# A change to a kernel

A Trainium2 kernel in raw Bass for eight cores. Each change is traced through the code before it is run; then its result is given, and at the end why.

## The inputs

From the reference program:

~~~python
kernel_name = 'mk_seq_postln_d2_jaxref_1024_09e852'
~~~

The reference program's inputs, by name, type and shape, before any split over the cores:

~~~text
L0_attn_x: float32 [8, 2048, 1024]
L0_attn_wq: float32 [1024, 256]
L0_attn_bq: float32 [256]
L0_attn_wqc: float32 [256, 896]
L0_attn_bqc: float32 [896]
L0_attn_wqr: float32 [1024, 128]
L0_attn_bqr: float32 [128]
L0_attn_wkv: float32 [1024, 256]
L0_attn_bkv: float32 [256]
L0_attn_wkr: float32 [1024, 128]
L0_attn_bkr: float32 [128]
L0_attn_wkc: float32 [256, 896]
L0_attn_bkc: float32 [896]
L0_attn_wv: float32 [256, 1024]
L0_attn_bv: float32 [1024]
L0_attn_wo: float32 [1024, 1024]
L0_attn_bo: float32 [1024]
L0_ffn_Wg: float32 [1024, 32]
L0_ffn_W1: float32 [32, 1024, 512]
L0_ffn_W2: float32 [32, 512, 1024]
L0_ffn_W3: float32 [32, 1024, 512]
L0_ffn_Ws1: float32 [1024, 1024]
L0_ffn_Ws2: float32 [1024, 1024]
L0_ffn_Ws3: float32 [1024, 1024]
L1_attn_wq: float32 [64, 1024]
L1_attn_wk: float32 [64, 1024]
L1_attn_wv: float32 [64, 1024]
L1_attn_wo: float32 [1024, 64]
L1_ffn_w_gate: int32 [3072, 1024]
L1_ffn_w_up: int32 [3072, 1024]
L1_ffn_w_down: int32 [1024, 3072]
~~~

## The kernel

This version passes the check below. Parts that the changes do not touch are left out, as marked.

~~~python
import math
import numpy as np
import ml_dtypes
import concourse.bass as bass
import concourse.mybir as mybir
from concourse.bass import IndirectOffsetOnAxis
from concourse.bass_utils import run_bass_kernel_spmd
F32 = mybir.dt.float32
BF16 = mybir.dt.bfloat16
I32 = mybir.dt.int32
U32 = mybir.dt.uint32
U8 = mybir.dt.uint8
AF = mybir.ActivationFunctionType
ALU = mybir.AluOpType
AX = mybir.AxisListType
S = 2048
D = 1024
NCH = 4
EXP = 32
CAP = 384
NBLK = EXP * 3
INVQ = 1.0 / 127.0
LNEPS = 1e-5
BIG = 1 << 20
RSQRT_MAGIC = float(0x5F3759DF)
UNITS = [(c, dd) for c in range(NCH) for dd in range(8)]
FIRST = [0]
for _c, _dd in UNITS:
    FIRST.append(FIRST[-1] + 4 * (_c + 1))
NSTEP = FIRST[-1]
STEP = []
# ... lines 32 to 34 left out
MASKED = [0]
for _u, _c, _dd, _kb in STEP:
    MASKED.append(MASKED[-1] + (_kb >= 4 * _c))
DIRECT = tuple(e for e in range(EXP) if e % 4 != 3)
STAGED = tuple(e for e in range(EXP) if e not in DIRECT)
CASTS = [("sh", 0), ("sh", 1)] + [("ex", e) for e in STAGED]
SWI = [(0, 0), (0, 1), (1, 0), (1, 1)] + [(2 + e, None) for e in range(EXP)] \
    + [(34, 2), (34, 3), (35, 2), (35, 3)] + [(36 + f, c) for f in range(6) for c in range(NCH)]
HSLOT = {u: i % 2 for i, u in enumerate(SWI)}
BANK = {"b0": 0, "b1": 1, "b2": 2, "b3": 3, "b4": 4, "b5": 5, "f6": 6, "f7": 7,
        "p0": 0, "p1": 2, "d4": 4, "d5": 5}
def source(p):
    if p < 2:
        return "sh", p
    if p < 34:
        e = p - 2
        return ("direct", e) if e in DIRECT else ("ex", e)
    if p < 36:
        return "sh", p - 34
    return "ffn", p - 36
def weights_ready(p):
    if source(p)[0] == "direct":
        n = 2 if p >= 5 else 6
        return [("wd", p, i) for i in range(n)]
    return [("wl", p)]
LOADED = {}
_sum = {}
for _p in range(42):
# ... lines 63 to 65 left out
    _sum[_q] = (_a + 64, _b + 32) if _kind == "direct" else (_a + 16, _b + 16)
    LOADED[_p] = ("w13_" + _q,) + _sum[_q] + ("w2_" + _q,)
def row_load(i):
    return ("yl", i // 2, i % 2)
def norm_one(tiles):
    a, b, c, d = tiles
    q = a // 4
    out = []
    for t in tiles:
        out += [("op", t, 0), ("oa", t, 0), ("op", t, 1), ("oa", t, 1)]
    out += [("L1", q), ("L2", a), ("L3", a)]
    for t in tiles:
        out += [("tp", t, 0), ("te", t, 0), ("tp", t, 1)]
        if t < d:
# ... lines 80 to 85 left out
def attention_plan():
    extra = {}
    def put(pos, item):
        extra.setdefault(int(pos), []).append(item)
# ... lines 90 to 107 left out
    for c in range(3):
        items = norm_one([4 * c + t for t in range(4)])
        begin = FIRST[8 * (c + 1)] + 10
        end = NSTEP + 9 if c == 2 else FIRST[8 * (c + 2)] - 4
        for i, it in enumerate(items):
            put(begin + (end - begin) * i / len(items), it)
            if it == ("op", 7, 1):
                put(begin + (end - begin) * i / len(items), ("ly", 3))
    return extra
def build_sequence():
    seq = []
    for c in range(NCH):
        seq += [("A", c, m) for m in range(3)]
        if c:
            seq.append(("G7", c - 1))
        seq += [("A", c, m) for m in range(3, 6)]
        if c + 2 < NCH:
            seq.append(("lx", c + 2))
        if c == 1:
            seq += [("lwo",), ("cast", 0)]
        if c >= 2:
            seq.append(("B", c - 2))
        if c:
            seq += [("SQ", c - 1, i) for i in range(3)]
        seq += [("V", c, j) for j in range(8)]
        for i in range(16):
            if c and i < 13:
                seq.append(("SQ", c - 1, i + 3))
            if i < 14:
                seq.append(("C", c, i))
            if c:
                seq.append(("N", c - 1, i))
            if c and i == 8:
                seq.append(("NX", c - 1, 0))
        if c:
            seq.append(("NX", c - 1, 1))
        seq.append(("RP", c))
        if c:
            seq.append(("NM", c - 1))
    seq += [("G7", 3), ("ly", 0), ("cast", 1), ("ly", 1), ("ly", 2)]
    extra = attention_plan()
    for g in range(NSTEP + 12):
        if g < NSTEP:
            seq.append(("S", g))
        if 2 <= g < NSTEP + 2:
            seq.append(("X", g - 2))
        if g == NSTEP + 1:
            seq += [("wl", 0), ("lt", 0), ("lt", 1), ("wl", 1)]
        seq += extra.get(g, [])
    late = norm_one([12, 13, 14, 15])
    first = [it for it in late if it[0] in ("op", "oa", "L1")]
    rest = [it for it in late if it[0] not in ("op", "oa", "L1")]
    seq += first + [("lt", 2)] + weights_ready(2)
    swi = []
    units = SWI[:4]
    for i, (p, c) in enumerate(units):
        for m in range(4):
            swi.append(("gu", p, c, m))
            if i:
                q, b = units[i - 1]
                swi += [("dn", q, b, 2 * m), ("dn", q, b, 2 * m + 1)]
                if m == 3 and b == 1:
                    swi += weights_ready(q + 3)
            take = 5
            swi += rest[:take]
            del rest[:take]
            if (i, m) == (2, 0):
                swi += rest
                rest = []
                swi.append(("lt", 3))
            if (i, m) == (2, 2):
                swi += [("tabs",)] + [("gt", b) for b in range(4)]
            if i == 3 and m >= 1:
                swi.append(("tr", m - 1))
    seq += swi
    for e in range(EXP):
        for m in range(4):
            seq.append(("eg", e, m))
            if (e, m) == (0, 0):
                seq += [("gt", b) for b in range(4, 11)]
            if e == 0:
                seq += [("dn", 1, 1, 2 * m), ("dn", 1, 1, 2 * m + 1)]
                if m == 3:
                    seq += weights_ready(4)
            elif m < 3:
                seq += [("ed", e - 1, 2 * m), ("ed", e - 1, 2 * m + 1), ("sc", 3 * (e - 1) + m)]
            if e + 1 < EXP and m < 3:
                b = 3 * (e + 1) + m
                seq.append(("tr", b))
                if b + 8 < NBLK:
                    seq.append(("gt", b + 8))
            if e and m == 2:
                seq += weights_ready(e + 4)
            if source(e + 3)[0] == "direct" and e >= 2 and m < 2:
                seq += [("wd", e + 3, 2 * m + 2), ("wd", e + 3, 2 * m + 3)]
    units = SWI[36:40]
    for i, (p, c) in enumerate(units):
        for m in range(4):
            seq.append(("gu", p, c, m))
            if i == 0:
                if m < 3:
                    seq += [("ed", 31, 2 * m), ("ed", 31, 2 * m + 1), ("sc", 93 + m)]
                    if m == 2:
                        seq.append(("wl", 36))
                else:
                    seq += [("wl1",), ("yl", 0, 0), ("yl", 0, 1), ("yl", 1, 0)]
            else:
                q, b = units[i - 1]
                seq += [("dn", q, b, 2 * m), ("dn", q, b, 2 * m + 1)]
                if m == 3 and b == 3 and q == 34:
                    seq.append(("wl", 37))
                for tt in {(1, 2): (0, 1), (1, 3): (2, 3)}.get((i, m), (m + 4,) if i == 2 else ()):
                    for hh in range(2):
                        seq += [("cb", tt, hh), row_load(2 * tt + hh + 3)]
                if q == 35:
                    seq += [row_load(16 + 2 * m + 3), row_load(16 + 2 * m + 4)]
                if i == 1 and m == 3 or i == 2 and m == 3:
                    seq.append(("MS", 2, i - 1, 0, 4))
                if i >= 2:
                    seq += [("M2", 4 * (i - 2) + m), ("t2", 4 * (i - 2) + m)]
                if i == 3:
                    seq.append(("kv", m))
    seq.append(("MS", 2, 2, 0, 4))
    for t in range(4):
        for hh in range(2):
            seq.append(("dn", 35, 3, 2 * t + hh))
            if 2 * (12 + t) + hh + 3 < 32:
                seq.append(row_load(2 * (12 + t) + hh + 3))
        seq += [("M2", 8 + t), ("t2", 8 + t), ("kv", 4 + t)]
    seq += [("wl", 38), ("MS", 2, 3, 0, 4), ("Q", 0), ("M2", 12), ("Q", 1), ("kv", 8), ("t2", 12),
            ("M2", 13), ("kv", 9), ("t2", 13), ("M2", 14), ("kv", 10), ("kv", 11), ("Q", 2), ("t2", 14),
            ("M2", 15), ("kv", 12), ("kv", 13), ("t2", 15), ("kv", 14), ("kv", 15), ("Q", 3), ("en",)]
    def third(c):
        return [("cx", c)] + [("ou", 4 * c + t, hf) for t in range(4) for hf in range(2)] \
            + [("MS", 3, c, 0, 4)]
    def back(c):
        return [it for t in range(4) for it in (("N2", 4 * c + t), ("t3", 4 * c + t))]
    seq += third(0) + back(0)
    units = SWI[40:]
    for i, (p, c) in enumerate(units):
        pieces = third(c + 1) + back(c + 1) if p == 36 and c < 3 else []
        for m in range(4):
            seq.append(("gu", p, c, m))
            seq += pieces[5 * m:5 * m + 5 if m < 3 else None]
            if i:
                q, b = units[i - 1]
                seq += [("dn", q, b, 2 * m), ("dn", q, b, 2 * m + 1)]
                if q == 41 and m == 3:
                    seq += [("MS", 4, b, 0, 4)] + [("Z", 4 * b + t) for t in range(4)]
                if m == 3 and b == 3 and q + 3 < 42:
                    seq.append(("wl", q + 3))
    for t in range(4):
        seq += [("dn", 41, 3, 2 * t), ("dn", 41, 3, 2 * t + 1)]
        if t == 1:
            seq += [("MS", 4, 3, 0, 2), ("Z", 12), ("Z", 13)]
        if t > 1:
            seq += [("MS", 4, 3, t, t + 1), ("Z", 12 + t)]
    return seq
SEQ = build_sequence()
class SelfSem:
    def __init__(self, eng, handle):
        self.eng = eng
        self.handle = handle
        self.n = 0
    def mark(self, instr):
        self.n += 1
        return instr.then_inc(self.handle, 1)
    def wait(self):
        self.eng.wait_ge(self.handle, self.n)
class Kern:
    def __init__(self):
        nc = bass.Bass("TRN2", target_bir_lowering=False)
        self.nc = nc
        self.sems = {}
        self.filled = {}
        self.taken = {}
        self.done = {}
        d = {}
        def din(name, shape, dt=F32):
            d[name] = nc.dram_tensor(name, shape, dt, kind="ExternalInput").ap()
        def dmid(name, shape, dt):
            return nc.dram_tensor(name, shape, dt, kind="Internal").ap()
# ... lines 290 to 311 left out
        self.out_d = nc.dram_tensor("y_out", [S, D], F32, kind="ExternalOutput").ap()
        def sb(name, shape, dt):
            return nc.alloc_sbuf_tensor(name, shape, dt).ap()
        self.psum = nc.alloc_psum_tensor("psum", [128, 4096], F32).ap()
# ... lines 316 to 345 left out
        self.scr = sb("scratch", [128, 206336], U8)
        self.memory()
    def at(self, off, elems, dt):
        size = 2 if dt == BF16 else 4
        return self.scr[:, off:off + elems * size].bitcast(dt)
    def memory(self):
# ... lines 352 to 358 left out
        self.xt = [h(23552 + 8192 * i, 4096).rearrange("p (k n) -> p k n", k=8) for i in range(2)]
        self.lat = {"kv": h(39936, 1024).rearrange("p (k n) -> p k n", k=2),
                    "q": h(41984, 1024).rearrange("p (k n) -> p k n", k=2)}
        self.bv_b = f(44032, 1024)
# ... lines 363 to 371 left out
        self.E = [h(180224 + 2048 * i, 1024).rearrange("p (i n) -> p i n", i=2) for i in range(3)]
        self.cx = [f(186368 + 2048 * i, 512) for i in range(2)]
        self.rb = [f(190464 + 2048 * i, 512) for i in range(2)]
        self.xb = [h(194560 + 2048 * i, 1024) for i in range(2)]
# ... lines 376 to 381 left out
        self.ones8 = f(205824, 128)[0:8, :]
        self.xT = h(81920, 16 * 1024).rearrange("p (t k n) -> p t k n", t=16, k=8)
        w13 = (114688, 139264, 65536)
        w2 = (131072, 155648, 163840)
        self.w13f = [h(o, 8192) for o in w13]
        self.w2f = [h(o, 4096) for o in w2]
        self.w13 = [w.rearrange("p (g k n) -> p g k n", g=2, k=8) for w in self.w13f]
        self.w2 = [w.rearrange("p (k n) -> p k n", k=4) for w in self.w2f]
        self.h = [h(172032 + 4096 * i, 2048).rearrange("p (k n) -> p k n", k=4) for i in range(2)]
# ... lines 391 to 399 left out
        self.l1wo = h(199680, 1024)[0:64, :]
        self.kv = h(201728, 2048).rearrange("p (t n) -> p t n", t=16)
        self.Q = h(180224, 2048)[0:64, :].rearrange("p (c n) -> p c n", c=4)
        self.l1c = h(184320, 2048)[0:64, :].rearrange("p (c n) -> p c n", c=4)
        self.en = h(188416, 64)[0:64, :]
    def __getitem__(self, name):
        if name not in self.sems:
            self.sems[name] = self.nc.alloc_semaphore(name=name)
        return self.sems[name]
    def bank(self, slot, n=1):
        b = BANK[slot]
        return self.psum[:, b * 512:(b + n) * 512]
    def take(self, slot, key):
        n = self.taken.get(slot, 0)
        self.taken[slot] = n + 1
        self.filled[key] = (slot, n + 1)
        return n, self["free_" + slot], self["full_" + slot]
    def stat(self, tt):
        o, r = 80 * (tt // 4 % 2), tt % 4
        s = self.st
        return s[:, o + 12 * r:o + 12 * r + 12], s[:, o + 68 + r:o + 69 + r], s[:, o + 72 + r:o + 73 + r]
    def use(self, key):
        slot, n = self.filled[key]
        return self["full_" + slot], n, self["free_" + slot], slot
def swi_last(p):
    if 2 <= p < 34:
        return ("ed", p - 2, 5)
    return ("dn", p, 1 if p < 2 else 3, 7)
def combined(i):
    tt, hf = i // 2, i % 2
    return ("cb", tt, hf) if tt < 8 else ("dn", 35, tt // 4, 2 * (tt % 4) + hf)
def fslot(i):
    return "f6" if i % 2 == 0 else "f7"
def norm_slot(tt, i):
    return "f7" if tt < 12 else fslot(i)
def context_bank(K, u, i):
    b = 4 + (2 * u + i) % 3
    return K.psum[:, b * 512:(b + 1) * 512]
# ... lines 438 to 443 left out
    slot = "b%d" % ((28 * c + m) % 6)
    n, free, full = K.take(slot, ("A", c, m))
# ... lines 446 to 448 left out
        mm = t.matmul(K.bank(slot), K.wA[:, m, k, :], x[:, k, :], start=(k == 0), stop=(k == 7))
    mm.then_inc(full, 1)
def pe_value(K, t, c, j):
    tt, hf = j // 2, j % 2
    if c == 0 and j == 0:
        t.wait_ge(K["wv"], 16)
    if j == 0:
        full, n, evacuated, slot = K.use(("A", c, 1))
        t.wait_ge(evacuated, n)
    slot = "b%d" % ((28 * c + 6 + j) % 6)
    n, free, full = K.take(slot, ("V", c, j))
# ... lines 460 to 462 left out
        mm = t.matmul(K.bank(slot), K.lat["kv"][:, k, tt * 128:(tt + 1) * 128],
                      K.wv[:, k, hf * 512:(hf + 1) * 512], start=(k == 0), stop=(k == 1))
    mm.then_inc(full, 1)
def pe_content(K, t, c, i):
# ... lines 467 to 471 left out
    if i == 7:
        full, n, evacuated, slot = K.use(("A", c, 3))
        t.wait_ge(evacuated, n)
    slot = "b%d" % ((28 * c + 14 + i) % 6)
    n, free, full = K.take(slot, ("C", c, i))
# ... lines 477 to 480 left out
        mm = t.matmul(K.bank(slot), K.wc[nm][:, k, m * 128:(m + 1) * 128], src[:, k, :],
                      start=(k == 0), stop=(k == 1))
    mm.then_inc(full, 1)
def pe_norms(K, t, c, i):
    slot = "f6" if i < 8 and c < 3 else "f7"
    if i % 8 == 0:
        n, free, full = K.take(slot, ("N", c, i // 8))
# ... lines 488 to 493 left out
    mm = t.matmul(K.bank(slot)[0:8, :], K.sel[:, dd * 8:(dd + 1) * 8], K.sq[i % 4],
                  start=(dd == 0), stop=(dd == 7))
    if dd == 7:
        mm.then_inc(K["full_" + slot], 1)
    else:
        mm.then_inc(K["sqmm"], 1)
def pe_bound(K, t, c):
    slot = "f6" if c < 2 else "f7"
    n, free, full = K.take(slot, ("B", c))
    t.wait_ge(free, n)
    t.wait_ge(K["diag"], c + 1)
    t.matmul(K.bank(slot)[:, 0:8], K.ones8, K.diag8, start=True, stop=True).then_inc(full, 1)
# ... lines 506 to 517 left out
        mm = t.matmul(ps[:, i, 128 * j:512],
                      K.k[po:po + 64, kb // 4, dd, (kb % 4) * 128:(kb % 4 + 1) * 128],
                      K.q[po:po + 64, c, dd, 128 * j:512], start=True, stop=True)
    mm.then_inc(K["score"], 1)
def pe_head(K, t, g, i):
    u, c, dd, kb = STEP[g]
    j = max(kb - 4 * c, 0)
    return t.matmul(context_bank(K, u, i)[:, 128 * j:512], K.v[:, kb, dd, 64 * i:64 * i + 128],
                    K.E[g % 3][:, i, 128 * j:512], start=(kb == 0), stop=(kb == 4 * c + 3))
# ... lines 527 to 552 left out
    slot = norm_slot(tt, hf)
    n, free, full = K.take(slot, ("op", tt, hf))
    t.wait_ge(free, n)
    for k in range(8):
        mm = t.matmul(K.bank(slot), K.q[:, c, k, r * 128:(r + 1) * 128],
                      K.wo[:, k, hf * 512:(hf + 1) * 512], start=(k == 0), stop=(k == 7))
    mm.then_inc(full, 1)
def pe_transpose32(K, t, tt, hf):
    slot = norm_slot(tt, hf)
    n, free, full = K.take(slot, ("tp", tt, hf))
    t.wait_ge(free, n)
    if hf == 0:
        t.wait_ge(K["yn1"], tt + 1)
    for j in range(4):
        k = 4 * hf + j
        mm = t.transpose(K.bank(slot)[:, j * 128:(j + 1) * 128], K.y[:, tt, k * 128:(k + 1) * 128],
                         K.identf)
    mm.then_inc(full, 1)
def pe_router(K, t, tt):
    slot = norm_slot(tt, tt)
    n, free, full = K.take(slot, ("rt", tt))
    t.wait_ge(free, n)
    for hf in range(2):
        f, m, evacuated, s = K.use(("tp", tt, hf))
        t.wait_ge(evacuated, m)
    for k in range(8):
        mm = t.matmul(K.bank(slot)[:, 0:32], K.xtf[:, k, :], K.wg[:, k * 32:(k + 1) * 32],
                      start=(k == 0), stop=(k == 7))
    mm.then_inc(full, 1)
def pe_prefix(K, t, c):
    slot = norm_slot(4 * c, 0)
    n, free, full = K.take(slot, ("pf", c))
    t.wait_ge(free, n)
    t.wait_ge(K["M"], c + 1)
    for r in range(4):
        o = K.bank(slot)[:, r * 32:(r + 1) * 32]
        mm = t.matmul(o, K.upper, K.M[:, r * 32:(r + 1) * 32], start=True, stop=False)
        for s in range(r):
            mm = t.matmul(o, K.allone, K.M[:, s * 32:(s + 1) * 32], start=False, stop=False)
        mm = t.matmul(o, K.allone, K.mrun, start=False, stop=True)
    mm.then_inc(full, 1)
def act_proj(K, a, c, m):
    full, n, free, slot = K.use(("A", c, m))
# ... lines 596 to 607 left out
def act_content(K, a, c, i):
    nm, m = ("k", i) if i < 7 else ("q", i - 7)
    full, n, free, slot = K.use(("C", c, i))
    a.wait_ge(full, n)
    dst = K.k[:, c, m, :] if nm == "k" else K.q[:, c, m, :]
    b = K.bkc if nm == "k" else K.bqc
    a.activation(dst, K.bank(slot), AF.Gelu, bias=b[:, m:m + 1]).then_inc(free, 1)
def act_rope_gelu(K, a, c):
    a.wait_ge(K["roped"], 2 * c + 2)
    a.activation(K.q[:, c, 7, :], K.rope["q"], AF.Gelu).then_inc(K["g7"], 1)
    a.activation(K.k[:, c, 7, :], K.rope["k"], AF.Gelu).then_inc(K["g7"], 1)
def act_exp(K, a, g):
    u, c, dd, kb = STEP[g]
    a.wait_ge(K["score"], g + 1)
    if dd == 0 and kb == 0:
        full, n, copied, slot = K.use(("B", c))
        a.wait_ge(copied, n)
    if g >= 3:
        a.wait_ge(K["ctx"], g - 2)
    j = max(kb - 4 * c, 0)
    ps = K.psum[:, (g % 2) * 1024:(g % 2 + 1) * 1024].rearrange("p (i n) -> p i n", i=2)
    a.activation(K.E[g % 3][:, :, 128 * j:512], ps[:, :, 128 * j:512], AF.Exp,
                 bias=K.negmb[:, c * 8 + dd:c * 8 + dd + 1], scale=0.125).then_inc(K["exp"], 1)
# ... lines 631 to 644 left out
def act_route(K, a, c):
    a.wait_ge(K["rsub"], c + 1)
    a.activation(K.sub, K.sub, AF.Exp)
    a.activation(K.t4, K.t4, AF.Exp).then_inc(K["rexp"], 1)
def rsqrt(K, v, own, x, half, r, a):
    bits = r.bitcast(I32)
    v.tensor_scalar(half, x, -0.5, None, ALU.mult)
# ... lines 652 to 662 left out
def dve_value(K, v, c, j):
    tt, hf = 4 * c + j // 2, j % 2
    full, n, free, slot = K.use(("V", c, j))
    if c == 0 and j == 0:
        v.wait_ge(K["bias"], 64)
    v.wait_ge(full, n)
    dst = K.v[:, tt, 4 * hf:4 * hf + 4, :].rearrange("p d (b n) -> p d b n", b=3)[:, :, 0:3:2, :]
    v.tensor_tensor(dst, K.bank(slot).rearrange("p (d i n) -> p d i n", d=4, i=2),
                    K.bv_b[:, hf * 512:(hf + 1) * 512].rearrange("p (d i n) -> p d i n", d=4, i=2),
                    ALU.add).then_inc(free, 1)
def dve_rope(K, v, own, c):
    for i, nm in enumerate("qk"):
        x, r = K.rope[nm], K.rot[nm]
        v.wait_ge(K["rot" + nm], 32 * (c + 1))
        if i == 0:
            v.wait_ge(K["cs%d" % (c % 2)], 32 * (c // 2 + 1))
        v.tensor_tensor(r, r, K.sin[c % 2], ALU.mult)
        own.mark(v.tensor_tensor(x, x, K.cos[c % 2], ALU.mult))
        own.wait()
        v.tensor_tensor(x, x, r, ALU.add).then_inc(K["roped"], 1)
# ... lines 683 to 685 left out
        full, n, free, slot = K.use(("C", c, dd + (7 if i < 8 else 0)))
# ... lines 687 to 691 left out
        full, n, free, slot = K.use(("N", freed // 16, freed % 16 // 8))
# ... lines 693 to 697 left out
def dve_norm_max(K, v, own, c, i):
    full, n, free, slot = K.use(("N", c, i))
    v.wait_ge(full, n)
    v.reduce_max(K.nrm8[:, 4 * i + c:4 * i + c + 1], K.bank(slot)[0:8, :], axis=AX.X).then_inc(free, 1)
    v.wait_ge(free, n)
def dve_bound(K, v, own, c):
# ... lines 704 to 716 left out
    own.wait()
    v.tensor_scalar(K.diag8, K.ident8, K.nr[:, 5:6], None, ALU.mult).then_inc(K["diag"], 1)
def dve_negmb(K, v, c):
    full, n, free, slot = K.use(("B", c))
    v.wait_ge(full, n)
    v.tensor_copy(K.negmb[:, c * 8:(c + 1) * 8], K.bank(slot)[:, 0:8]).then_inc(free, 1)
def dve_mask(K, v, g):
    u, c, dd, kb = STEP[g]
    j = kb - 4 * c
    e = K.E[g % 3][:, :, 128 * j:128 * j + 128]
    v.wait_ge(K["exp"], g + 1)
    v.tensor_tensor(e, e, K.tri.rearrange("p (i n) -> p i n", i=2), ALU.mult).then_inc(K["msk"], 1)
def dve_evac(K, v, u, i):
    cx, p = K.cx[u % 2], 64 * i
    if i:
        v.wait_ge(K["ctx"], FIRST[u + 1])
        if u >= 2:
            v.wait_ge(K["nrm"], u - 1)
    else:
        v.wait_ge(K["lns"], 2 * u + 1)
    v.tensor_copy(cx[p:p + 64, :], context_bank(K, u, i)[p:p + 64, :]).then_inc(K["cxe"], 1)
def dve_norm(K, v, u):
    c, dd = UNITS[u]
    v.wait_ge(K["rcp"], u + 1)
    v.wait_ge(K["cxe"], 2 * u + 2)
    v.tensor_tensor(K.q[:, c, dd, :], K.cx[u % 2], K.rb[u % 2], ALU.mult).then_inc(K["nrm"], 1)
def dve_half_stats(K, v, tt, hf):
    s = K.stat(tt)[0]
    v.bn_stats(s[:, 6 * hf:6 * hf + 6], K.y[:, tt, hf * 512:(hf + 1) * 512]).then_inc(K["st"], 1)
    K.done["st"] = K.done.get("st", 0) + 1
    K.done["st", tt] = K.done["st"]
def dve_outproj(K, v, tt, hf):
    full, n, free, slot = K.use(("op", tt, hf))
    if hf == 0:
        v.wait_ge(K["yx%d" % (tt // 4)], 16)
    v.wait_ge(full, n)
    y = K.y[:, tt, hf * 512:(hf + 1) * 512]
    v.tensor_tensor(y, y, K.bank(slot), ALU.add).then_inc(free, 1)
    v.wait_ge(free, n)
    dve_half_stats(K, v, tt, hf)
def dve_stats(K, v, own, norm, c, lo, hi):
    o = 80 * (c % 2)
    col = lambda f, k=1: K.st[:, o + f + lo * k:o + f + hi * k]
    v.wait_ge(K["st"], K.done["st", 4 * c + hi - 1])
    mv = K.st[:, o + 48:o + 56].rearrange("p (t k) -> p t k", k=2)
    for t in range(lo, hi):
        op = v.bn_aggr(mv[:, t, :], K.st[:, o + 12 * t:o + 12 * t + 12])
    own.mark(op)
    own.wait()
    mean = mv[:, lo:hi, 0:1].rearrange("p t o -> p (t o)")
    own.mark(v.tensor_scalar(col(56), mv[:, lo:hi, 1:2].rearrange("p t o -> p (t o)"), LNEPS, None, ALU.add))
    own.wait()
    rsqrt(K, v, own, col(56), col(60), col(68), col(64))
    v.scalar_tensor_tensor(col(72), mean, -1.0, col(68), ALU.mult, ALU.mult).then_inc(K["rstd%d" % norm], 1)
    K.done["rstd%d" % norm] = K.done.get("rstd%d" % norm, 0) + 1
    for t in range(lo, hi):
        K.done["rstd%d" % norm, 4 * c + t] = K.done["rstd%d" % norm]
def dve_norm1_row(K, v, tt):
    _, rstd, shift = K.stat(tt)
    v.wait_ge(K["rstd1"], K.done["rstd1", tt])
    if tt >= 2:
        v.wait_ge(K["xn%d" % (tt % 2)], 16 * (tt // 2))
    v.tensor_scalar(K.xb[tt % 2], K.y[:, tt, :], rstd, shift, ALU.mult, ALU.add).then_inc(K["xb1"], 1)
def dve_norm1_y(K, v, tt):
    _, rstd, shift = K.stat(tt)
    v.wait_ge(K["xb1"], tt + 1)
    y = K.y[:, tt, :]
    v.tensor_scalar(y, y, rstd, shift, ALU.mult, ALU.add).then_inc(K["yn1"], 1)
def dve_transpose32(K, v, tt, hf):
    full, n, free, slot = K.use(("tp", tt, hf))
    v.wait_ge(full, n)
    if tt and hf == 0:
        v.wait_ge(K["xtb"], tt)
        if tt % 4 == 0:
            v.wait_ge(K["slot"], tt // 4)
    v.tensor_copy(K.xtf[:, 4 * hf:4 * hf + 4, :],
                  K.bank(slot).rearrange("p (k n) -> p k n", k=4)).then_inc(free, 1)
def dve_row_t(K, v, tt):
    for hf in range(2):
        full, n, free, slot = K.use(("tp", tt, hf))
        v.wait_ge(free, n)
    if tt:
        v.wait_ge(K["x1s"], 16 * tt)
    v.tensor_copy(K.xtb, K.xtf).then_inc(K["xtb"], 1)
def dve_logits(K, v, tt):
    full, n, free, slot = K.use(("rt", tt))
    v.wait_ge(full, n)
    v.tensor_copy(K.lgc[:, (tt % 4) * 32:(tt % 4) * 32 + 32], K.bank(slot)[:, 0:32]).then_inc(free, 1)
def dve_choose(K, v, own, c):
    for r in range(4):
        full, n, free, slot = K.use(("rt", 4 * c + r))
# ... lines 808 to 836 left out
def dve_slots(K, v, own, c):
    full, n, free, slot = K.use(("pf", c))
# ... lines 839 to 846 left out
    if c < 3:
        own.mark(v.reduce_sum(K.mtot.rearrange("p (e o) -> p e o", o=1),
                              K.M.rearrange("p (t e) -> p e t", t=4), axis=AX.X))
    own.wait()
    if c < 3:
        own.mark(v.tensor_tensor(K.mrun, K.mrun, K.mtot, ALU.add))
    own.mark(v.tensor_scalar(K.jj, K.pos, 128.0, None, ALU.is_ge))
    own.mark(v.tensor_scalar(K.rk, K.pos, float(CAP), float(BIG), ALU.is_ge, ALU.mult))
    own.wait()
    own.mark(v.scalar_tensor_tensor(K.jj, K.pos, 256.0, K.jj, ALU.is_ge, ALU.add))
    own.mark(v.scalar_tensor_tensor(K.rk, K.pos, float(NBLK), K.rk, ALU.mult, ALU.add))
    own.wait()
    own.mark(v.scalar_tensor_tensor(K.rk, K.ixf, 3.0, K.rk, ALU.mult, ALU.add))
    own.wait()
    own.mark(v.scalar_tensor_tensor(K.rk, K.jj, float(1 - 128 * NBLK), K.rk, ALU.mult, ALU.add))
    own.wait()
    v.wait_ge(K["rexp"], c + 1)
    own.mark(v.reduce_sum(K.se.rearrange("p (t o) -> p t o", o=1),
                          K.sub.rearrange("p (t e) -> p t e", t=4), axis=AX.X))
    v.tensor_copy(K.sidx[:, c * 16:(c + 1) * 16], K.rk)
    own.wait()
    own.mark(v.reciprocal(K.se, K.se))
    own.wait()
    pw = K.payload.bitcast(F32).rearrange("p (t r w) -> p t r w", t=16, r=4)
    v.tensor_tensor(pw[:, 4 * c:4 * c + 4, :, 2:3].rearrange("p t r o -> p t (r o)"),
                    K.t4.rearrange("p (t r) -> p t r", t=4),
                    K.se.rearrange("p (t o) -> p t o", o=1).broadcast_to([128, 4, 4]),
                    ALU.mult).then_inc(K["slot"], 1)
def pe_gate_up(K, t, p, c, m):
    s = p % 3
    if m == 0:
        t.wait_ge(K[LOADED[p][0]], LOADED[p][1])
        if (p, c) in ((0, 0), (0, 1), (34, 2), (34, 3)):
            t.wait_ge(K["x1l%d" % c], 16)
        if p == 36:
            for tt in (4 * c + 2, 4 * c + 3):
                full, n, evacuated, slot = K.use(("t3", tt))
                t.wait_ge(evacuated, n)
    slot = "p%d" % (m % 2)
    n, free, full = K.take(slot, ("gu", p, c, m))
    if n:
        t.wait_ge(free, n)
    for g in range(2):
        o = K.bank(slot, 2)[:, g * 512:(g + 1) * 512].rearrange("p (t n) -> p t n", t=4)
        for k in range(8):
            mm = t.matmul(o, K.w13[s][:, g, k, m * 128:(m + 1) * 128], K.xT[:, 4 * c:4 * c + 4, k, :],
                          start=(k == 0), stop=(k == 7))
    mm.then_inc(full, 1)
def pe_down(K, t, p, c, j):
    s, hb = p % 3, K.h[HSLOT[p, c]]
    r, hf = j // 2, j % 2
    if j == 0:
        t.wait_ge(K[LOADED[p][3]], LOADED[p][2])
        full, n, multiplied, slot = K.use(("gu", p, c, 2))
        t.wait_ge(multiplied, n)
        full, n, multiplied, slot = K.use(("gu", p, c, 3))
        t.wait_ge(multiplied, n)
    slot = "d%d" % (4 + hf)
    n, free, full = K.take(slot, ("dn", p, c, j))
    if n:
        t.wait_ge(free, n)
    for k in range(4):
        mm = t.matmul(K.bank(slot), hb[:, k, r * 128:(r + 1) * 128],
                      K.w2[s][:, k, hf * 512:(hf + 1) * 512], start=(k == 0), stop=(k == 3 and p != 35))
    if p == 35:
        i = 8 * c + j
        t.wait_ge(K["yr%d" % (i % 3)], 16 * (i // 3 + 1))
        for k in range(4):
            mm = t.matmul(K.bank(slot), K.identb, K.yr[i % 3][:, k, :], start=False, stop=(k == 3))
    mm.then_inc(full, 1)
def pe_expert_gate_up(K, t, e, m):
    p = e + 2
    s = p % 3
    if m == 0:
        t.wait_ge(K[LOADED[p][0]], LOADED[p][1])
        for b in (3 * e + 1, 3 * e + 2):
            full, n, evacuated, slot = K.use(("tr", b))
            t.wait_ge(evacuated, n)
    slot = "p%d" % (m % 2)
    n, free, full = K.take(slot, ("eg", e, m))
    t.wait_ge(free, n)
    for g in range(2):
        o = K.bank(slot, 2)[:, g * 512:g * 512 + CAP]
        for k in range(8):
            mm = t.matmul(o, K.w13[s][:, g, k, m * 128:(m + 1) * 128], K.xe[e % 2][:, k, :],
                          start=(k == 0), stop=(k == 7))
    mm.then_inc(full, 1)
def pe_expert_down(K, t, e, j):
    s, hb = (e + 2) % 3, K.h[HSLOT[e + 2, None]]
    r, hf = j // 2, j % 2
    if j == 0:
        t.wait_ge(K[LOADED[e + 2][3]], LOADED[e + 2][2])
        full, n, multiplied, slot = K.use(("eg", e, 2))
        t.wait_ge(multiplied, n)
        full, n, multiplied, slot = K.use(("eg", e, 3))
        t.wait_ge(multiplied, n)
    slot = "d%d" % (4 + hf)
    n, free, full = K.take(slot, ("ed", e, j))
    t.wait_ge(free, n)
    for k in range(4):
        mm = t.matmul(K.bank(slot), hb[:, k, r * 128:(r + 1) * 128],
                      K.w2[s][:, k, hf * 512:(hf + 1) * 512], start=(k == 0), stop=(k == 3))
    mm.then_inc(full, 1)
def pe_rows(K, t, b):
    slot = fslot(b)
    n, free, full = K.take(slot, ("tr", b))
    t.wait_ge(free, n)
    t.wait_ge(K["xg%d" % (b % 8)], 16 * (b // 8 + 1))
    for k in range(8):
        mm = t.transpose(K.bank(slot).bitcast(BF16)[:, k * 128:(k + 1) * 128],
                         K.xg[b % 8][:, k * 128:(k + 1) * 128], K.identb)
    mm.then_inc(full, 1)
def pe_combine(K, t, tt, hf):
    slot, i = fslot(hf), 2 * tt + hf
    n, free, full = K.take(slot, ("cb", tt, hf))
    t.wait_ge(free, n)
    t.wait_ge(K["yr%d" % (i % 3)], 16 * (i // 3 + 1))
    for r in range(4):
        mm = t.matmul(K.bank(slot), K.identb, K.yr[i % 3][:, r, :], start=(r == 0), stop=(r == 3))
    mm.then_inc(full, 1)
def pe_rows_back(K, t, tt, norm):
    slot = fslot(tt)
    n, free, full = K.take(slot, ("t%d" % norm, tt))
    t.wait_ge(free, n)
    t.wait_ge(K["row%d" % norm], tt + 1)
    for k in range(8):
        mm = t.transpose(K.bank(slot).bitcast(BF16)[:, k * 128:(k + 1) * 128],
                         K.xb2[tt % 2][:, k * 128:(k + 1) * 128], K.identb)
    mm.then_inc(full, 1)
def pe_keyval(K, t, tt):
    slot = fslot(tt)
    n, free, full = K.take(slot, ("kv", tt))
    t.wait_ge(free, n)
    f, m, evacuated, s = K.use(("t2", tt))
    t.wait_ge(evacuated, m)
    if tt == 0:
        t.wait_ge(K["l1w"], 48)
    for k in range(8):
        mm = t.matmul(K.bank(slot)[:, 0:128], K.xT[:, tt, k, :], K.l1wkv[:, k, :],
                      start=(k == 0), stop=(k == 7))
    mm.then_inc(full, 1)
def pe_query(K, t, c):
    slot = "d%d" % (4 + c % 2)
    n, free, full = K.take(slot, ("Q", c))
    t.wait_ge(free, n)
    for tt in (4 * c + 2, 4 * c + 3):
        f, m, evacuated, s = K.use(("t2", tt))
        t.wait_ge(evacuated, m)
    o = K.bank(slot)[0:64, :].rearrange("p (t n) -> p t n", t=4)
    for k in range(8):
        mm = t.matmul(o, K.l1wq[:, k, :], K.xT[:, 4 * c:4 * c + 4, k, :], start=(k == 0), stop=(k == 7))
    mm.then_inc(full, 1)
def pe_energy(K, t):
    n, free, full = K.take("p0", ("en",))
    t.wait_ge(free, n)
    for tt in (14, 15):
        f, m, evacuated, s = K.use(("kv", tt))
        t.wait_ge(evacuated, m)
    for tt in range(16):
        mm = t.matmul(K.bank("p0")[0:64, 0:64], K.kv[:, tt, 0:64], K.kv[:, tt, 64:128],
                      start=(tt == 0), stop=(tt == 15))
    mm.then_inc(full, 1)
def pe_linear_context(K, t, c):
    slot = fslot(c)
    n, free, full = K.take(slot, ("cx", c))
    t.wait_ge(free, n)
    f, m, evacuated, s = K.use(("Q", c))
    t.wait_ge(evacuated, m)
    f, m, evacuated, s = K.use(("en",))
    t.wait_ge(evacuated, m)
    t.matmul(K.bank(slot)[0:64, :], K.en, K.Q[:, c, :], start=True, stop=True).then_inc(full, 1)
def pe_linear_out(K, t, tt, hf):
    slot = "d%d" % (4 + hf)
    n, free, full = K.take(slot, ("ou", tt, hf))
    t.wait_ge(free, n)
    f, m, evacuated, s = K.use(("cx", tt // 4))
    t.wait_ge(evacuated, m)
    t.matmul(K.bank(slot), K.l1c[:, tt // 4, (tt % 4) * 128:(tt % 4 + 1) * 128],
             K.l1wo[:, hf * 512:(hf + 1) * 512], start=True, stop=True).then_inc(full, 1)
def act_gate(K, a, p, c, m):
    full, n, free, slot = K.use(("gu", p, c, m))
    a.wait_ge(full, n)
    a.activation(K.h[HSLOT[p, c]][:, m, :], K.bank(slot), AF.Silu,
                 scale=INVQ if p >= 36 else 1.0).then_inc(K["silu"], 1)
def act_expert_gate(K, a, e, m):
    full, n, free, slot = K.use(("eg", e, m))
    a.wait_ge(full, n)
    a.activation(K.h[HSLOT[e + 2, None]][:, m, 0:CAP], K.bank(slot)[:, 0:CAP],
                 AF.Silu).then_inc(K["silu"], 1)
def act_rows(K, a, b):
    full, n, free, slot = K.use(("tr", b))
    a.wait_ge(full, n)
    a.copy(K.xe[(b // 3) % 2][:, :, (b % 3) * 128:(b % 3 + 1) * 128],
           K.bank(slot).bitcast(BF16).rearrange("p (k n) -> p k n", k=8)).then_inc(free, 1)
# ... lines 1041 to 1044 left out
    full, n, free, slot = K.use(("ed", e, j))
# ... lines 1046 to 1053 left out
def act_norm_y(K, a, tt, norm):
    _, rstd, shift = K.stat(tt)
    a.wait_ge(K["row%d" % norm], tt + 1)
    y = K.y[:, tt, :]
    a.activation(y, y, AF.Identity, bias=shift, scale=rstd).then_inc(K["yn%d" % norm], 1)
def act_rows_back(K, a, tt, norm):
    full, n, free, slot = K.use(("t%d" % norm, tt))
    a.wait_ge(full, n)
    a.copy(K.xT[:, tt, :, :],
           K.bank(slot).bitcast(BF16).rearrange("p (k n) -> p k n", k=8)).then_inc(free, 1)
def act_keyval(K, a, tt):
    full, n, free, slot = K.use(("kv", tt))
    a.wait_ge(full, n)
    a.copy(K.kv[:, tt, :], K.bank(slot)[:, 0:128]).then_inc(free, 1)
def act_query(K, a, c):
    full, n, free, slot = K.use(("Q", c))
    a.wait_ge(full, n)
    a.activation(K.Q[:, c, :], K.bank(slot)[0:64, :], AF.Copy,
                 scale=math.sqrt(3.0) / 8.0).then_inc(free, 1)
def act_linear_context(K, a, c):
    full, n, free, slot = K.use(("cx", c))
    a.wait_ge(full, n)
    a.copy(K.l1c[:, c, :], K.bank(slot)[0:64, :]).then_inc(free, 1)
def act_final(K, a, tt):
    _, rstd, shift = K.stat(tt)
    a.wait_ge(K["rstd4"], K.done["rstd4", tt])
    y = K.y[:, tt, 512:1024]
    a.activation(y, y, AF.Identity, bias=shift, scale=rstd).then_inc(K["outa"], 1)
def silu_count(u, m):
    return 4 * SWI.index(u) + m + 1
def dve_up(K, v, p, c, m):
    full, n, free, slot = K.use(("gu", p, c, m))
    v.wait_ge(K["silu"], silu_count((p, c), m))
    hb = K.h[HSLOT[p, c]][:, m, :]
    v.tensor_tensor(hb, hb, K.bank(slot, 2)[:, 512:1024], ALU.mult).then_inc(free, 1)
def dve_down(K, v, p, c, j):
    full, n, free, slot = K.use(("dn", p, c, j))
    tt, hf = 4 * c + j // 2, j % 2
# ... lines 1092 to 1117 left out
def dve_expert_up(K, v, e, m):
    full, n, free, slot = K.use(("eg", e, m))
    v.wait_ge(K["silu"], silu_count((e + 2, None), m))
    hb = K.h[HSLOT[e + 2, None]][:, m, 0:CAP]
    v.tensor_tensor(hb, hb, K.bank(slot, 2)[:, 512:512 + CAP], ALU.mult).then_inc(free, 1)
def dve_expert_down(K, v, e, j):
# ... lines 1124 to 1126 left out
    full, n, free, slot = K.use(("ed", e, j))
# ... lines 1128 to 1135 left out
def dve_combine(K, v, tt, hf):
    full, n, free, slot = K.use(("cb", tt, hf))
    c = tt // 4
    y = K.y[:, tt, hf * 512:(hf + 1) * 512]
    f, m, added, s = K.use(("dn", 1, c, 2 * (tt % 4) + hf))
    v.wait_ge(added, m)
    v.wait_ge(full, n)
    v.tensor_tensor(y, y, K.bank(slot), ALU.add).then_inc(free, 1)
    v.wait_ge(free, n)
    dve_half_stats(K, v, tt, hf)
def dve_norm_row(K, v, tt, norm):
    _, rstd, shift = K.stat(tt)
    v.wait_ge(K["rstd%d" % norm], K.done["rstd%d" % norm, tt])
    prior = ("t%d" % norm, tt - 2) if tt >= 2 else ("t%d" % (norm - 1), tt + 14)
    if prior in K.filled:
        full, n, free, slot = K.use(prior)
        v.wait_ge(full, n)
    v.tensor_scalar(K.xb2[tt % 2], K.y[:, tt, :], rstd, shift, ALU.mult,
                    ALU.add).then_inc(K["row%d" % norm], 1)
def dve_energy(K, v):
    full, n, free, slot = K.use(("en",))
    v.wait_ge(full, n)
    v.tensor_copy(K.en, K.bank(slot)[0:64, 0:64]).then_inc(free, 1)
def dve_linear_out(K, v, tt, hf):
    full, n, free, slot = K.use(("ou", tt, hf))
# ... lines 1161 to 1171 left out
def dve_final(K, v, tt):
    _, rstd, shift = K.stat(tt)
    v.wait_ge(K["rstd4"], K.done["rstd4", tt])
    y = K.y[:, tt, 0:512]
    v.tensor_scalar(y, y, rstd, shift, ALU.mult, ALU.add).then_inc(K["outv"], 1)
def tensor_program(K, t):
    for it in SEQ:
# ... lines 1179 to 1226 left out
    for it in SEQ:
# ... lines 1228 to 1263 left out
    for it in SEQ:
# ... lines 1265 to 1324 left out
def pool_input(K, g, c):
    x = K.d["xt"][c].rearrange("p (k n) -> p k n", k=8)
    for i in range(2):
        g.dma_start(K.xt[c % 2][:, 4 * i:4 * i + 4, :],
                    x[:, 4 * i:4 * i + 4, :]).then_inc(K["xt%d" % (c % 2)], 16)
def pool_cast(K, g, k):
    if k >= 2:
        g.wait_ge(K["cast%d" % (k % 2)], 16 * (k // 2))
    kind, i = CASTS[k]
    src = K.d["wsh" if kind == "sh" else "wex"][i]
    g.dma_start(K.stage[kind][i], src, max_dma_last_dim=4096).then_inc(K["cast%d" % (k % 2)], 16)
def pool_residual(K, g, c):
    g.wait_ge(K["ly%d" % c], 16)
    g.dma_start(K.y[:, 4 * c:4 * c + 4, :],
                K.d["xr"].rearrange("(t p) d -> p t d", p=128)[:, 4 * c:4 * c + 4, :],
                accum_op=ALU.add).then_inc(K["yx%d" % c], 16)
def pool_slots(K, g, c):
    g.wait_ge(K["slot"], c + 1)
    if c == 0:
        g.wait_ge(K["sl0"], 16)
    for i in range(16 * c, 16 * c + 16):
        g.indirect_dma_start(K.slots, IndirectOffsetOnAxis(K.sidx[:, i:i + 1], 0),
                             K.payload[:, 4 * i:4 * i + 4], None, bounds_check=K.edge["slots"],
                             oob_is_err=False).then_inc(K["sl"], 16)
def pool_gather(K, g, b):
# ... lines 1350 to 1364 left out
        full, n, free, slot = K.use(("tr", b - 8))
        g.wait_ge(full, n)
    g.indirect_dma_start(K.xg[b % 8], None, K.xn1, IndirectOffsetOnAxis(K.tabs[:, 4 * b:4 * b + 1], 0),
                         bounds_check=K.edge["rows"], oob_is_err=False).then_inc(K["xg%d" % (b % 8)], 16)
def pool_scatter(K, g, b):
    for hf in range(2):
        full, n, evacuated, slot = K.use(("ed", b // 3, 2 * (b % 3) + hf))
        g.wait_ge(evacuated, n)
    g.indirect_dma_start(K.pairs, IndirectOffsetOnAxis(K.tabs[:, 4 * b + 1:4 * b + 2], 0),
                         K.og[b % 6], None, bounds_check=K.edge["pairs"],
                         oob_is_err=False).then_inc(K["sct%d" % (b % 6)], 16)
def pool_weights(K, g, p, i):
    s, (kind, w) = p % 3, source(p)
    if i == 0 and p == 2:
        for hf in range(2):
# ... lines 1380 to 1382 left out
        full, n, free, slot = K.use(swi_last(p - 3))
        g.wait_ge(full, n)
    src = K.d["wex"][w][:, 2048 * i:2048 * (i + 1)]
    if i < 4:
        g.dma_start(K.w13f[s][:, 2048 * i:2048 * (i + 1)], src).then_inc(K[LOADED[p][0]], 16)
    else:
        g.dma_start(K.w2f[s][:, 2048 * (i - 4):2048 * (i - 3)], src).then_inc(K[LOADED[p][3]], 16)
def pool_ffn_weights(K, g, p):
    s, (kind, w) = p % 3, source(p)
    full, n, free, slot = K.use(swi_last(p - 3))
    g.wait_ge(full, n)
    g.dma_start(K.w13f[s], K.d["wff"][w][:, 0:8192]).then_inc(K[LOADED[p][0]], 16)
    g.dma_start(K.w2f[s], K.d["wff"][w][:, 8192:12288]).then_inc(K[LOADED[p][3]], 16)
def pool_linear_weights(K, g):
    for i in range(6):
        g.wait_ge(K["sct%d" % i], 16 * 16)
    g.dma_start(K.l1wq, K.d["l1wq"].rearrange("p (k n) -> p k n", k=8)).then_inc(K["l1w"], 16)
    g.dma_start(K.l1wkv, K.d["l1wkv"].rearrange("p (k n) -> p k n", k=8)).then_inc(K["l1w"], 16)
    g.dma_start(K.l1wo, K.d["l1wo"]).then_inc(K["l1w"], 16)
def gpsimd_program(K, g):
    K.edge = {"slots": g.to_reg(128 * NBLK - 1), "rows": g.to_reg(S - 1), "pairs": g.to_reg(4 * S - 1)}
# ... lines 1404 to 1413 left out
    for it in SEQ:
# ... lines 1415 to 1437 left out
def sync_rope_tables(K, s, c):
    s.dma_start(K.cos[c % 2], K.d["ropecos"][:, c * 512:(c + 1) * 512]).then_inc(K["cs%d" % (c % 2)], 16)
    s.dma_start(K.sin[c % 2], K.d["ropesin"][:, c * 512:(c + 1) * 512]).then_inc(K["cs%d" % (c % 2)], 16)
def sync_rotate(K, s, c, m):
    nm = "q" if m == 4 else "k"
    full, n, evacuated, slot = K.use(("A", c, m))
    s.wait_ge(evacuated, n)
    s.dma_start(K.rot[nm][0:64, :], K.rope[nm][64:128, :]).then_inc(K["rot" + nm], 16)
    s.dma_start(K.rot[nm][64:128, :], K.rope[nm][0:64, :]).then_inc(K["rot" + nm], 16)
def sync_rows_in(K, s, c):
    if c == 0:
        full, n, free, slot = K.use(("C", 3, 13))
        s.wait_ge(full, n)
        for j in (6, 7):
            full, n, evacuated, slot = K.use(("V", 3, j))
            s.wait_ge(evacuated, n)
    if c == 3:
        for hf in range(2):
# ... lines 1456 to 1460 left out
def sync_weights(K, s, p):
# ... lines 1462 to 1465 left out
        for hf in range(2):
# ... lines 1467 to 1469 left out
        full, n, free, slot = K.use(swi_last(p - 3))
# ... lines 1471 to 1473 left out
    st = K.stage[kind][w]
    s.dma_start(K.w13f[p % 3], st[:, 0:8192]).then_inc(K[LOADED[p][0]], 16)
    s.dma_start(K.w2f[p % 3], st[:, 8192:12288]).then_inc(K[LOADED[p][3]], 16)
def sync_program(K, s):
    d = K.d
# ... lines 1479 to 1497 left out
    for it in SEQ:
# ... lines 1499 to 1543 left out
def build_program():
    K = Kern()
    with K.nc.Block() as blk:
        @blk.tensor
        def _(t):
            tensor_program(K, t)
        @blk.vector
        def _(v):
            vector_program(K, v)
        @blk.scalar
        def _(a):
            scalar_program(K, a)
        @blk.gpsimd
        def _(g):
            gpsimd_program(K, g)
        @blk.sync
        def _(s):
            sync_program(K, s)
    return K
def tiles(w, k):
    return np.ascontiguousarray(w.reshape(k, 128, -1).transpose(1, 0, 2).reshape(128, -1))
def prep_shared(inputs):
# ... lines 1566 to 1598 left out
    out["iota32"] = np.tile(np.arange(32, dtype=f)[None, :], (128, 1))
# ... lines 1600 to 1623 left out
def kernel(**inputs):
    x = np.asarray(inputs["L0_attn_x"], np.float32)
    shared = prep_shared(inputs)
    K = build_program()
# ... lines 1628 to 1637 left out
~~~

## The check

Each version is built for the chip and then run in the instruction-level simulator with its race detector on. The run must end, and the outputs must be finite and agree with the reference within bounds. A version can fail by a data race, a semaphore race, a deadlock, NaN or inf, wrong values, a read of memory that it has not written, or a refusal by the build. The simulator fills memory that was never written with NaN and refuses most reads of bytes that still belong to an earlier tile.

## Change 1, to the kernel above

~~~diff
--- before.py
+++ after.py
@@ -139,9 +139,10 @@
                 seq.append(("N", c - 1, i))
             if c and i == 8:
                 seq.append(("NX", c - 1, 0))
+            if i == 11:
+                seq.append(("RP", c))
         if c:
             seq.append(("NX", c - 1, 1))
-        seq.append(("RP", c))
         if c:
             seq.append(("NM", c - 1))
     seq += [("G7", 3), ("ly", 0), ("cast", 1), ("ly", 1), ("ly", 2)]
@@ -203,7 +204,11 @@
     units = SWI[36:40]
     for i, (p, c) in enumerate(units):
         for m in range(4):
+            if i >= 2:
+                seq.append(("M2", 4 * (i - 2) + m))
             seq.append(("gu", p, c, m))
+            if i >= 2:
+                seq.append(("t2", 4 * (i - 2) + m))
             if i == 0:
                 if m < 3:
                     seq += [("ed", 31, 2 * m), ("ed", 31, 2 * m + 1), ("sc", 93 + m)]
@@ -223,32 +228,40 @@
                     seq += [row_load(16 + 2 * m + 3), row_load(16 + 2 * m + 4)]
                 if i == 1 and m == 3 or i == 2 and m == 3:
                     seq.append(("MS", 2, i - 1, 0, 4))
-                if i >= 2:
-                    seq += [("M2", 4 * (i - 2) + m), ("t2", 4 * (i - 2) + m)]
                 if i == 3:
                     seq.append(("kv", m))
     seq.append(("MS", 2, 2, 0, 4))
     for t in range(4):
+        seq.append(("M2", 8 + t))
+        if t == 2:
+            seq.append(("MS", 2, 3, 0, 2))
         for hh in range(2):
             seq.append(("dn", 35, 3, 2 * t + hh))
             if 2 * (12 + t) + hh + 3 < 32:
                 seq.append(row_load(2 * (12 + t) + hh + 3))
-        seq += [("M2", 8 + t), ("t2", 8 + t), ("kv", 4 + t)]
-    seq += [("wl", 38), ("MS", 2, 3, 0, 4), ("Q", 0), ("M2", 12), ("Q", 1), ("kv", 8), ("t2", 12),
-            ("M2", 13), ("kv", 9), ("t2", 13), ("M2", 14), ("kv", 10), ("kv", 11), ("Q", 2), ("t2", 14),
-            ("M2", 15), ("kv", 12), ("kv", 13), ("t2", 15), ("kv", 14), ("kv", 15), ("Q", 3), ("en",)]
+        seq += [("t2", 8 + t), ("kv", 4 + t)]
+        if t == 2:
+            seq.append(("M2", 12))
+    seq += [("wl", 38), ("MS", 2, 3, 2, 4), ("M2", 13), ("t2", 12), ("Q", 0), ("t2", 13), ("M2", 14),
+            ("kv", 8), ("kv", 9), ("M2", 15), ("Q", 1), ("t2", 14), ("kv", 10), ("t2", 15), ("kv", 11),
+            ("Q", 2), ("kv", 12), ("kv", 13), ("kv", 14), ("kv", 15), ("Q", 3), ("en",)]
+    def out(c, tiles):
+        return [("ou", 4 * c + t, hf) for t in tiles for hf in range(2)]
+    def back(c, tiles):
+        return [("N2", 4 * c + t) for t in tiles], [("t3", 4 * c + t) for t in tiles]
+    first, second = back(0, (0, 1)), back(0, (2, 3))
+    seq += [("cx", 0)] + out(0, (0, 1)) + [("MS", 3, 0, 0, 2)] + first[0] + out(0, (2, 3)) + first[1] \
+        + [("gh", 36, 0, 0), ("gh", 36, 0, 1), ("MS", 3, 0, 2, 4)] + second[0] + second[1]
     def third(c):
-        return [("cx", c)] + [("ou", 4 * c + t, hf) for t in range(4) for hf in range(2)] \
-            + [("MS", 3, c, 0, 4)]
-    def back(c):
-        return [it for t in range(4) for it in (("N2", 4 * c + t), ("t3", 4 * c + t))]
-    seq += third(0) + back(0)
+        rows = [it for t in range(4) for it in (("N2", 4 * c + t), ("t3", 4 * c + t))]
+        return [[("cx", c)] + out(c, (0, 1)), out(c, (2, 3)) + [("MS", 3, c, 0, 4)] + rows[:1],
+                rows[1:4] + rows[4:5], rows[5:]]
     units = SWI[40:]
     for i, (p, c) in enumerate(units):
-        pieces = third(c + 1) + back(c + 1) if p == 36 and c < 3 else []
+        pieces = third(c + 1) if p == 36 and c < 3 else [[]] * 4
         for m in range(4):
             seq.append(("gu", p, c, m))
-            seq += pieces[5 * m:5 * m + 5 if m < 3 else None]
+            seq += pieces[m]
             if i:
                 q, b = units[i - 1]
                 seq += [("dn", q, b, 2 * m), ("dn", q, b, 2 * m + 1)]
@@ -874,6 +887,7 @@
                     ALU.mult).then_inc(K["slot"], 1)
 def pe_gate_up(K, t, p, c, m):
     s = p % 3
+    half = ("gu", p, c, m) in K.filled
     if m == 0:
         t.wait_ge(K[LOADED[p][0]], LOADED[p][1])
         if (p, c) in ((0, 0), (0, 1), (34, 2), (34, 3)):
@@ -883,15 +897,33 @@
                 full, n, evacuated, slot = K.use(("t3", tt))
                 t.wait_ge(evacuated, n)
     slot = "p%d" % (m % 2)
-    n, free, full = K.take(slot, ("gu", p, c, m))
-    if n:
-        t.wait_ge(free, n)
+    if half:
+        full = K["full_" + slot]
+    else:
+        n, free, full = K.take(slot, ("gu", p, c, m))
+        if n:
+            t.wait_ge(free, n)
+    lo = 2 if half else 0
     for g in range(2):
         o = K.bank(slot, 2)[:, g * 512:(g + 1) * 512].rearrange("p (t n) -> p t n", t=4)
         for k in range(8):
-            mm = t.matmul(o, K.w13[s][:, g, k, m * 128:(m + 1) * 128], K.xT[:, 4 * c:4 * c + 4, k, :],
-                          start=(k == 0), stop=(k == 7))
+            mm = t.matmul(o[:, lo:4, :], K.w13[s][:, g, k, m * 128:(m + 1) * 128],
+                          K.xT[:, 4 * c + lo:4 * c + 4, k, :], start=(k == 0), stop=(k == 7))
     mm.then_inc(full, 1)
+def pe_gate_up_half(K, t, p, c, m):
+    s = p % 3
+    t.wait_ge(K[LOADED[p][0]], LOADED[p][1])
+    for tt in (4 * c, 4 * c + 1):
+        full, n, evacuated, slot = K.use(("t3", tt))
+        t.wait_ge(evacuated, n)
+    slot = "p%d" % (m % 2)
+    n, free, full = K.take(slot, ("gu", p, c, m))
+    t.wait_ge(free, n)
+    for g in range(2):
+        o = K.bank(slot, 2)[:, g * 512:(g + 1) * 512].rearrange("p (t n) -> p t n", t=4)
+        for k in range(8):
+            t.matmul(o[:, 0:2, :], K.w13[s][:, g, k, m * 128:(m + 1) * 128],
+                     K.xT[:, 4 * c:4 * c + 2, k, :], start=(k == 0), stop=(k == 7))
 def pe_down(K, t, p, c, j):
     s, hb = p % 3, K.h[HSLOT[p, c]]
     r, hf = j // 2, j % 2
@@ -974,7 +1006,7 @@
                          K.xb2[tt % 2][:, k * 128:(k + 1) * 128], K.identb)
     mm.then_inc(full, 1)
 def pe_keyval(K, t, tt):
-    slot = fslot(tt)
+    slot = fslot(tt + 1)
     n, free, full = K.take(slot, ("kv", tt))
     t.wait_ge(free, n)
     f, m, evacuated, s = K.use(("t2", tt))
~~~

### Trace

1. Hunks in order.
 - RP hunk: ("RP", c) moves from after the i loop to the end of trip i == 11. Touches rope, rot, roped.
 - Units loop: M2 moves before gu and t2 after gu, for i >= 2. Touches xb2, row2, f6/f7.
 - Tail: M2 8..15, t2 and MS 2,3 are reordered, and MS 2,3 is split into (0,2) and (2,4). Touches st, xb2, row2, yn2.
 - Layer 3: MS 3,0 is split, the "gh" items are added, and third() now returns four lists.
 - pe_gate_up: a `half` test on K.filled, a `lo` offset and slices `o[:, lo:4, :]`.
 - pe_gate_up_half: a new function on p0/p1.
 - pe_keyval: the slot becomes fslot(tt + 1).

2. RP. dve_rope waits `K["rot" + nm], 32 * (c + 1)` and the cs semaphore. Rotation DMAs wait on the evacuation of ("A", c, m) with m for q or k. All A items of chunk c come before its C items, so at i == 11 nothing later in the sequence has to run first. On DVE, RP now stands between SQ(c-1, 14) and SQ(c-1, 15). Does its `own` counting break? `own.n` is counted at emission, in program order, so each wait covers the marks before it. The reader is act_rope_gelu, with `K["roped"], 2 * c + 2`, and the order of roped increments over c is unchanged. How the sync queue uses RP is left out. Nothing printed breaks.

3. Units loop. At i = 2, M2 0..3 come out at m = 0..3. MS 2,0 was emitted at i = 1, m = 3, so `K.done["rstd2", tt]` exists. At i = 3, M2 4..7 follow MS 2,1, emitted at i = 2, m = 3. Each t2 tt comes after its M2 tt, with M2 in the order 0, 1, ..., 7. pe_rows_back waits `K["row2"], tt + 1`; with ascending M2 order the (tt+1)-th increment is that of tile tt. Closed for these eight tiles.

4. Statistics reuse. Tiles 12..15 use offset 80, as tiles 4..7 do. Can MS 2,3,0,2 overwrite rstd or shift while act_norm_y(4..7) still reads them? Before MS at t = 2, DVE runs M2 10, which waits for t2 8 full. t2 8 takes f6. The last f6 user before it is kv 3, since fslot(4) = f6, and PE waits for its release by act_keyval(3). With M2 on ScalarE at its SEQ position (scalar_program's dispatch is left out), act_norm_y(7) precedes that on the strict-FIFO queue. On that placement, the chain t2 8 full, M2 10, MS closes the reuse. `K.done["st", 13]` is set by the dn(35, 3, 0..3) items at t = 0 and 1, as long as dve_down does the statistics there; its lines are left out.

5. Tail loop by hand.
 - t = 0: M2 8, dn 0, dn 1, t2 8, kv 4.
 - t = 1: M2 9, dn 2, dn 3, t2 9, kv 5.
 - t = 2: M2 10, MS 2,3,0,2, dn 4, dn 5, t2 10, kv 6, then `seq.append(("M2", 12))`.
 - t = 3: M2 11, dn 6, dn 7, t2 11, kv 7.
 - After the loop: wl 38, MS 2,3,2,4, M2 13, t2 12, and so on.
 So the M2 order is 8, 9, 10, 12, 11, 13, 14, 15. Tile 12 comes before tile 11.

6. Is row2 tied to the tile? dve_norm_row ends with `.then_inc(K["row%d" % norm], 1)`, a plain count. M2 0..10 bring it to 11, M2 12 to 12 and M2 11 to 13. pe_rows_back(11) waits `K["row2"], tt + 1`, which is 12. That value is met by M2 12. But t2 11 reads `K.xb2[11 % 2]` = xb2[1], which M2 11 writes; M2 12 writes xb2[0]. The wait therefore does not cover the bytes it guards.

7. Does another wait order t2 11 after M2 11?
 - PE waits for f7 before t2 11. The last f7 user is kv 6 (fslot(7) = f7), freed by act_keyval(6), which on ScalarE stands before M2 12 and M2 11.
 - dn 6 and dn 7 on PE wait for d4 and d5, released when DVE evacuates dn 4 and dn 5. In DVE order those stand before M2 12.
 - dn 6 has i = 30 and waits on yr0 up to 16 * 11. Row load 30 is issued at t = 1, hh = 1, and the printed helper combined() ties such loads to earlier rows; dn 7 waits on load 31, issued at t = 2. Neither item stands after M2 11.
 - Do dn 6 or dn 7 themselves depend on M2 11? In pe_down the w2 load and the gu multiplications waited for at j == 0 are long past, and besides the slots and row loads above nothing else is waited for.
 No printed edge leads from M2 11's completion to t2 11.

8. Is the opposite order enforced, so that M2 11 waits for the read? M2 11 waits for `prior` = ("t2", 9), not for t2 11. So the DVE write of xb2[1] and PE's eight transposes of xb2[1] are unordered. PE may read tile 9's old row data, or a half-written row. The Trainium skill's overview states that engines run independently and that unsynchronised access to the same memory is a real hazard.

9. Does the swap deadlock first? M2 12 waits for t2 10 full, emitted earlier, which waits for row2 >= 11, reached by M2 10. ScalarE at M2 12 waits for row2 >= 13, reached by M2 11, which needs only t2 9. act_norm_y(11) then waits for 12, already past. t2 12 waits for 13, reached by M2 11 after M2 12, so it is safe. No cycle appears up to here.

10. Remaining tail. M2 13 waits for t2 11 full, and t2 13 waits for row2 >= 14, so order is regained. The kv slots swap parity; act_keyval finds its slot through K.use, which follows K.filled. Q 3 needs t2 14 and t2 15, both earlier. en needs kv 14 and kv 15, both earlier.

11. "gh". The dispatch in tensor_program is left out, and no hunk shows a case for it. Two readings exist. Called, it takes p0 and p1 with both halves; the later gu finds `half` true and writes columns 256..511 with start=True. That second start clears the has_written bits over the bank, but the first half's groups are already complete and their data stay, as the PSUM page states. Not called, `half` is false and lo = 0, the old form. Neither reading supplies a wait for step 7. How an unknown item is treated cannot be told from the printed lines.

12. Layer 3. N2 0, 1 follow MS 3,0,0,2, and N2 2, 3 follow MS 3,0,2,4. N2 and t3 stay in ascending order in back() and third(), so row3 keeps its meaning. Step 5's fault does not recur here.

13. Weighing. The fault met first is the swap of M2 12 and M2 11: the row2 count of 12 is earned by the wrong tile, and xb2[1] is written by VectorE and read by TensorE with nothing ordering them. The missing order holds on every schedule, while stale values would depend on timing. The "gh" dispatch is an open point but lesser. The forecast is that the race detector reports xb2 at tile 11.

Verdict before the run: it fails with a data race (chance of passing: 6 in 100).

### Result

The version failed with a data race.

~~~text
RaceCondition: Single-core race (core 0)
READ(scratch) without proper synchronization with prior op WRITE(scratch) which is DVE instruction #1214, but this READ is only synchronized with DVE instructions through #1213.
Prior Instruction I-14920 : DVE TensorScalarPtr out=[dt.bfloat16@scratch_set+97280:[[103168, 128], [1, 1024]]] in=[dt.float32@scratch_set+11264:[[51584, 128], [1, 1024]], dt.float32@st_set+71:[[160, 128], [1, 1]], dt.float32@st_set+75:[[160, 128], [1, 1]]] op0=AluOpType.mult reverse0=False op1=AluOpType.add reverse1=False apply_transpose=False is_tensor_scalar_addr=False is_scalar_tensor_tensor=False is_tensor_tensor_scan=False negate_second_output=False  update:S[row2]++1
Current Instruction I-8989 :  PE Matmult out=[dt.bfloat16@psum_set+7168:[[8192, 128], [1, 128]]] in=[dt.bfloat16@identb_s_set:[[128, 128], [1, 128]], dt.bfloat16@scratch_set+97280:[[103168, 128], [1, 128]]] start_tensor_calc=True stop_tensor_calc=True is_transpose=True tile_size=(128, 128) tile_position=(0, 0) 
~~~

## Trying a fix

Steps 5 to 7 already found it. `st_set+71` and `y` offset 11264 (11 * 1024) mark the write as M2 11 into `xb2[1]`; `scratch_set+97280` read into PSUM 7168, bank f7, is t2 11. Its wait reaches only DVE #1213, evidently M2 12, not #1214. `("M2", 12)` must follow M2 11.

~~~diff
--- before.py
+++ after.py
@@ -241,5 +241,5 @@
                 seq.append(row_load(2 * (12 + t) + hh + 3))
         seq += [("t2", 8 + t), ("kv", 4 + t)]
-        if t == 2:
+        if t == 3:
             seq.append(("M2", 12))
     seq += [("wl", 38), ("MS", 2, 3, 2, 4), ("M2", 13), ("t2", 12), ("Q", 0), ("t2", 13), ("M2", 14),
~~~

M2 now ascends from 0 to 15, so count 12 of `row2` belongs to tile 11 and count 13 to tile 12. M2 12 waits for t2 10, emitted at t = 2, and its statistics come from the first half of MS 2,3, so no cycle appears. M2 12 still precedes the second half. The remaining risk is a fault that the first one hid: the left-out dispatch of "gh", or layer 3's split statistics. Chance of passing: 78 in 100.

The patched version passed the check.

The run confirms that the printed order passes once M2 12 follows M2 11; the patched version was not run on a chip. The patch cures the fault and adds no wait. It gives up M2 12 standing before dn 6 and dn 7 of unit (35, 3); directly after M2 11 at t = 3 would keep that and also give ascending counts, untried. The other hunks passed only together.

## Why change 1 failed

The deciding rule comes from the code: `dve_norm_row` only adds 1 to row2, so `t.wait_ge(K["row%d" % norm], tt + 1)` covers its own tile only if at most `tt` other M2 items stand before that tile's. For all 16 tiles together that means ascending order, and before the change they ran from 0 to 15. M2 11 had 12 items before it; M2 12 had only 11, so t2 12 stayed covered.

A chip would be exposed too: the overview page of the Trainium skill says that engines run independently and that unsynchronised access is a real hazard, so t2 11 could transpose tile 9's old row (not run).

The trace in hindsight. The forecast was right. Step 6 decided it, by setting the count of 12 against the tile that earns it; step 7 then found no other edge.

Step 9, "which needs only t2 9", is false: `dve_norm_row` also waits `K["rstd%d" % norm]`, here met by MS 2,2, emitted earlier, so the conclusion of no cycle stands.

Step 4 rested on the left-out dispatch of scalar_program and on dve_down for the statistics; step 11 left the "gh" dispatch open. The patched version keeps the gh items, the split MS and the kv slot swap, so the check accepts those together; which reading of gh holds is still not shown.

To carry over. When a sequence is reordered and a semaphore is a plain count waited for as `tt + 1`, list the producers in their new order and check that each count can be reached only once the tile whose buffer the waiter reads has been produced, or that another wait orders the two.
